# A change to a kernel

A Trainium2 kernel in raw Bass. Each change is traced through the code before it is run; then its result is given, and at the end why.

## The inputs

From the reference program:

~~~python
kernel_name = 'mk_decoder_postln_d1_seqx_r8_f287f1'
~~~

The reference program's inputs, by name, type and shape:

~~~text
x: float32 [32, 64, 128]
ctx_1024: float32 [32, 64, 128]
L0_attn_wq_sem: float32 [128, 64]
L0_attn_wk_sem: float32 [128, 64]
L0_attn_wq_geo: float32 [128, 64]
L0_attn_wk_geo: float32 [128, 64]
L0_attn_wv: float32 [128, 128]
L0_attn_wo: float32 [128, 128]
L0_attn_k_sem_null: float32 [64]
L0_attn_k_geo_null: float32 [64]
L0_attn_v_null: float32 [128]
L0_xattn_Wq: float32 [128, 128]
L0_xattn_bq: float32 [128]
L0_xattn_Wk: float32 [128, 128]
L0_xattn_bk: float32 [128]
L0_xattn_Wv: float32 [128, 128]
L0_xattn_bv: float32 [128]
L0_xattn_Wo: float32 [128, 128]
L0_xattn_bo: float32 [128]
L0_ffn_W1: float32 [8, 128, 512]
L0_ffn_b1: float32 [8, 512]
L0_ffn_W2: float32 [8, 512, 128]
L0_ffn_b2: float32 [8, 128]
L0_ffn_Wr: float32 [128, 8]
L0_ffn_br: float32 [8]
~~~

## The kernel

This version passes the check below. Parts that the changes do not touch are left out, as marked.

~~~python
from contextlib import ExitStack
import numpy as np
import concourse.bass as bass
from concourse import mybir
ALU = mybir.AluOpType
ACT = mybir.ActivationFunctionType
AX = mybir.AxisListType
F32 = mybir.dt.float32
BF16 = mybir.dt.bfloat16
I32 = mybir.dt.int32
U32 = mybir.dt.uint32
P = 128
B, T, D = 32, 64, 128
H, HD = 16, 8
E, F = 8, 512
NT = B * T // P
BPT = P // T
EPS = 1e-5
STRIPS, HPS = 4, 4
FC = F // P
SLOTS = (NT * P + E * (P - 1)) // P
REGION = NT * P + P
ROW = D + 2
# ... lines 24 to 30 stand in the diff
          ("same_pos", T), ("chan8", 8), ("batch_rows", 128), ("batch_tile", 128), ("tap_of", 64),
          ("band", 128), ("batch_ind", 2), ("rev8", 8), ("thresholds", 16), ("upto8", 64), ("region_at", E), ("slot_row", SLOTS),
          ("slot_j", SLOTS), ("minus_half", 16), ("earlier", P)]
COL, _at = {}, 0
for _n, _w in CONSTS:
    COL[_n] = (_at, _at + _w)
# ... lines 37 to 39 left out
class Tile:
    def __init__(self, c, i=None, U=1):
        self.c, self.i, self.U = c, i, U
        self.n = c if i is None else i * U + c
    def __add__(self, k):
        return Tile(self.c + k, self.i, self.U)
    def ring(self, size):
        return self.c % size
    def turn(self, size):
        return self.c // size if self.i is None else self.i * (self.U // size) + self.c // size
# ... lines 50 to 56 left out
def decoder_layer(nc, a, out):
    with ExitStack() as ctx:
        def sb(name, shape, dt=F32):
            return ctx.enter_context(nc.sbuf_tensor(name, shape, dt))
        def sem(name):
            return ctx.enter_context(nc.semaphore(name))
        rows_dram = nc.dram_tensor("token_rows", (E * REGION + P, ROW), F32, kind="Internal").ap()
        ps = ctx.enter_context(nc.psum_tensor("ps", [P, 8, 512], F32))
# ... lines 65 to 71 left out
        w1, w2 = sb("w1", [P, E * F]), sb("w2", [P, E * FC * D])
# ... lines 73 to 76 left out
        def const(name, parts=P):
            lo, hi = COL[name]
            return consts[0:parts, lo:hi]
        ident = const("ident")
# ... lines 81 to 85 left out
        qkT, q_strips, k4 = sb("qkT", [P, 2, 2 * P]), sb("q_strips", [P, 2, STRIPS, P]), sb("k4", [P, 2, 2, BPT, HPS, T])
        v_blocks = sb("v_blocks", [P, 4, BPT * 8 * PAIR])
# ... lines 88 to 92 left out
        y_all, y2_all = sb("y_all", [P, NT, D]), sb("y2_all", [P, NT, D])
# ... lines 94 to 100 left out
        w_taps, w_perm = sb("w_taps", [P, NT * 64]), sb("w_perm", [P, P])
        circ, cw = sb("circ", [P, NT, P]), sb("cw", [P, NT, D])
        x2T = sb("x2T", [P, NT, P])
        rows = sb("rows", [P, NT, ROW])
        lg, lmax, lex = sb("lg", [P, NT, E]), sb("lmax", [P, NT]), sb("lex", [P, NT, E])
        lsum, eqr, first, onehot = sb("lsum", [P, NT]), sb("eqr", [P, NT, E]), sb("first", [P, NT]), sb("onehot", [P, NT, E], BF16)
        slot_f, slot_a, slots = sb("slot_f", [P, NT, E]), sb("slot_a", [P, NT]), sb("slots", [P, NT], U32)
        cnt, over, ntile = sb("cnt", [P, E]), sb("over", [P, E, 16]), sb("ntile", [P, E])
        cnt_i, tmp64, end_t = sb("cnt_i", [P, E], I32), sb("tmp64", [P, E, E]), sb("end_t", [P, E])
# ... lines 110 to 115 stand in the diff
        z, z_stats, z_mv, z_rstd = sb("z", [P, 2, D]), sb("z_stats", [P, 2, 6]), sb("z_mv", [P, 2, 2]), sb("z_rstd", [P, 2, 2])
        z_out = sb("z_out", [P, RING, D])
        S = {name: sem(name) for name in """
            wqk_in consts_in late_consts_in router_in weights_in attn_in x_in0 x_in1 x_in2 x_in3 x_all_in ctxT_in ffn_in ids_in pad_row_in
            mask_ready blocks_clear blocks_zero knull_ready vnull_ready bv_ready wvo_ready bvo_done bvo_ready
            proj_done rope_b_done rope_done v_done qkT_ready null_taken q_ready k4_ready v_ready
            null_done null_sub exp0 exp1 scored0 scored1 used0 used1 max_a0 max_a1 max0 max1 probsT_done0 probsT_done1 probsT_ready
# ... lines 123 to 132 stand in the diff
        x_in = [S[f"x_in{r}"] for r in range(4)]
        def count_first(eng, *values):
            values = [v if isinstance(v, int) else eng.to_reg(v) for v in values]
            eng.wait_ge(S["consts_in"], 16)
            return values if len(values) > 1 else values[0]
        class Experts:
            def __init__(self, eng):
                self.eng = eng
                self.regs = [eng.alloc_register(f"expert{r}") for r in range(RING)]
            def load(self, t):
# ... lines 143 to 148 stand in the diff
        stored = [S[f"out_st{r}"] for r in range(RING)]
        scores_ps = [ps[:, half, :].rearrange("p (h k) -> p h k", k=T) for half in range(2)]
        nullT_ps, wo_ps = ps[0:16, 2, 0:P], ps[:, 2, 128:256]
        probsT_ps = [ps[:, 4 + half, :] for half in range(2)]
        attn_ps, attnT_ps = ps[:, 6, 0:H * (HD + 1)], ps[:, 6, 256:384]
# ... lines 154 to 157 left out
        def _(sp):
            def load_x(t):
                if t.i is not None or t.c >= 4:
                    sp.wait_ge(S["v_done"], t.n - 3)
                sp.dma_start(xT[:, t.ring(4), :], a["xT"][:, bass.ds(t.n * P, P)]).then_inc(x_in[t.ring(4)], 16)
            sp.dma_start(wqk[:, :], a["wqk"]).then_inc(S["wqk_in"], 16)
            load_x(Tile(0))
            sp.dma_start(consts[:, 0:FIRST_CONSTS], a["consts"][:, 0:FIRST_CONSTS]).then_inc(S["consts_in"], 16)
            sp.dma_start(wv[:, :], a["wv"]).then_inc(S["attn_in"], 16)
            load_x(Tile(1))
            sp.dma_start(cols[:, :], a["cols"]).then_inc(S["attn_in"], 16)
            sp.dma_start(vnull_bc[:, :], a["v_null"].partition_broadcast(16)).then_inc(S["attn_in"], 16)
            load_x(Tile(2))
            sp.dma_start(wo[:, :], a["wo"]).then_inc(S["attn_in"], 16)
            load_x(Tile(3))
            sp.dma_start(xattn_w[:, :, :], a["xattn_w"]).then_inc(S["weights_in"], 16)
            sp.dma_start(bo_bc[:, :], a["bo"].partition_broadcast(P)).then_inc(S["weights_in"], 16)
            sp.dma_start(ctxT[:, :], a["ctxT"]).then_inc(S["ctxT_in"], 16)
            sp.dma_start(x_all[:, :, :], a["x"].rearrange("(t p) d -> p t d", p=P)).then_inc(S["x_all_in"], 16)
            sp.dma_start(consts[:, FIRST_CONSTS:], a["consts"][:, FIRST_CONSTS:]).then_inc(S["late_consts_in"], 16)
            sp.dma_start(wr[:, :], a["wr"]).then_inc(S["router_in"], 16)
            sp.dma_start(br_bc[:, :], a["br"].partition_broadcast(P)).then_inc(S["router_in"], 16)
            sp.dma_start(token_ids[:, :], a["token_ids"]).then_inc(S["ids_in"], 16)
            sp.dma_start(pad_row[:, :], a["pad_row"].partition_broadcast(P)).then_inc(S["pad_row_in"], 16)
            sp.wait_ge(S["pad_row_in"], 16)
            sp.dma_start(rows_dram[E * REGION:, :], pad_row[:, :]).then_inc(S["empties_in"], 16)
            with sp.Fori(0, NT // 4 - 1) as i:
                for c in range(4, 8):
                    load_x(Tile(c, i, 4))
            sp.dma_start(w1[:, :], a["w1"]).then_inc(S["ffn_in"], 16)
# ... lines 188 to 196 stand in the diff
            sp.wait_ge(S["cnt_ready"], 1)
            for e in range(E):
# ... lines 199 to 208 stand in the diff
                    load_rows(Tile(c, i, RING), False)
            for n in range(RING + RING * n0, SLOTS):
                load_rows(Tile(n), True)
        @block.gpsimd
        def _(pool):
# ... lines 214 to 220 stand in the diff
                nc.gpsimd.tensor_tensor(ra, ra, rope_b[:, r, :].rearrange("p (h c) -> p h c", c=4), ALU.add).then_inc(S["rope_done"], 1)
# ... lines 222 to 228 stand in the diff
                    strips = slice(2 * half, 2 * half + 2)
                    nc.gpsimd.tensor_tensor(q_strips[rows_h, r, strips, :], qkT[rows_h, r, 0:P].unsqueeze(1).to_broadcast([64, 2, P]),
                                            const("strip")[rows_h, strips].unsqueeze(2).to_broadcast([64, 2, P]), ALU.mult).then_inc(S["k4_ready"], 1)
# ... lines 232 to 244 stand in the diff
                if not static or t.c + 4 < NT:
                    rope_add(t + 4)
            run_steps(pool, attn_step, NT - 3, 4, 1)
            def inverse_std(k, mean_var, g, ready, eps_done, done):
                tiles = slice(4 * g, 4 * g + 4)
                pool.wait_ge(S[ready], 4 * g + 4)
                nc.gpsimd.tensor_scalar(var_eps[:, k, tiles], mean_var[:, tiles, 1], EPS, None, ALU.add).then_inc(S[eps_done], 1)
                pool.wait_ge(S[eps_done], g + 1)
                nc.gpsimd.tensor_tensor(rstd[:, k, tiles], var_eps[:, k, tiles], const("minus_half")[:, tiles], ALU.pow).then_inc(S[done], 1)
            pool.wait_ge(S["k4_ready"], 4 * NT)
            pool.wait_ge(S["ids_in"], 16)
            nc.gpsimd.tensor_copy(rows[:, :, D + 1:D + 2].bitcast(I32).squeeze(2), token_ids[:, :])
# ... lines 257 to 262 stand in the diff
                pool.wait_ge(S["slots_ready"], g + 1)
                pool.wait_ge(S["gate_ready"], g + 1)
# ... lines 265 to 271 stand in the diff
                nc.gpsimd.tensor_tensor(z_rstd[:, r, 1:2], z_rstd[:, r, 0:1], const("minus_half")[:, 0:1], ALU.pow).then_inc(S["z_rs"], 1)
                turn = count_first(pool, t.n + 1)
                pool.wait_ge(S["z_ready"], turn)
                pool.indirect_dma_start(out=out, out_offset=bass.IndirectOffsetOnAxis(ap=z_token[:, q, :].bitcast(U32), axis=0),
                                        in_=z_out[:, q, :], in_offset=None, bounds_check=NT * P - 1,
                                        oob_is_err=False).then_inc(stored[q], 16)
# ... lines 278 to 288 left out
        def _(pe):
            def project(t):
                pe.wait_ge(x_in[t.ring(4)], (t.turn(4) + 1) * 16)
                if t.i is not None or t.c >= 2:
                    pe.wait_ge(S["null_taken"], 1 if t.i is None and t.c == 2 else t.n - 2)
                nc.tensor.matmul(proj_ps, xT[:, t.ring(4), :], wqk[:, :], start=True, stop=True).then_inc(S["proj_done"], 1)
            def turn_qk(t):
                r = t.ring(2)
                pe.wait_ge(S["rope_done"], t.n + 1)
                if t.i is not None or t.c >= 1:
                    pe.wait_ge(S["v_ready"], t.n)
                nc.tensor.transpose(qkT_ps[:, 0:128], roped[:, r, 0:128], ident)
                nc.tensor.transpose(qkT_ps[:, 128:256], roped[:, r, 128:256], ident)
                for b in range(BPT):
                    for half in range(2):
                        last = nc.tensor.matmul(v_ps[64 * half:64 * half + 64, b * P:(b + 1) * P], xT[:, t.ring(4), b * T:(b + 1) * T],
                                                wv[:, :], start=True, stop=True)
                last.then_inc(S["v_done"], 1)
            def scores(t, half):
# ... lines 308 to 310 left out
                if t.i is not None or t.c >= 1:
                    pe.wait_ge(used[half], t.n)
                for s in range(2):
                    for b in range(BPT):
                        last = nc.tensor.matmul(ps[b * T:(b + 1) * T, half, 256 * s:256 * s + 256],
                                                q_strips[:, r, 2 * half + s, b * T:(b + 1) * T],
                                                k4[:, r, half, b, :, :], start=True, stop=True)
                last.then_inc(scored[half], 1)
                if half == 0:
                    pe.wait_ge(S["rope_b_done"], t.n + 3 if t.i is not None else 2 if t.c == 0 else min(t.c + 3, NT))
                    nc.tensor.matmul(null_ps, qkT[:, r, 0:P], knull[:, :], start=True, stop=True).then_inc(S["null_done"], 1)
            def turn_probs(t, half):
                r = t.ring(2)
                pe.wait_ge(exped[half], t.n + 1)
                if half == 0 and (t.i is not None or t.c >= 1):
                    pe.wait_ge(S["probsT_ready"], t.n)
                for c in range(4 * half, 4 * half + 4):
                    last = nc.tensor.transpose(probsT_ps[half][:, (c % 4) * P:(c % 4 + 1) * P], probs[:, r, c * P:(c + 1) * P], ident)
                if half == 1:
                    if t.i is not None or t.c >= 3:
                        pe.wait_ge(S["wo_used"], t.n - 2)
                    last = nc.tensor.transpose(nullT_ps, probs[:, r, H * T:H * T + H], ident)
                last.then_inc(probsT_done[half], 1)
            def mix_values(t):
# ... lines 335 to 337 left out
                if t.i is not None or t.c >= 1:
                    pe.wait_ge(S["attnT_ready"], t.n)
                nc.tensor.matmul(attn_ps, nullT[:, r, :], vnull[:, :], start=True, stop=False, skip_group_check=True)
                for c in range(8):
                    for b in range(BPT):
                        at = PAIR * (8 * b + c)
                        last = nc.tensor.matmul(ps[b * T:(b + 1) * T, 6, PAIR * c:PAIR * (c + 1)], probsT[:, r, c, b * T:(b + 1) * T],
                                                v_blocks[:, t.ring(4), at:at + PAIR], start=False, stop=True, skip_group_check=True)
                last.then_inc(S["attn_done"], 1)
            def turn_attn(t):
                pe.wait_ge(S["attn_ready"], t.n + 1)
                nc.tensor.transpose(attnT_ps, attn[:, t.ring(2), :], ident).then_inc(S["attnT_done"], 1)
            def project_out(t, read):
                pe.wait_ge(S["attnT_ready"], t.n + 1)
                pe.wait_ge(S["probsT_ready"], read.n + 1)
                nc.tensor.matmul(wo_ps, attnT[:, t.ring(2), :], wo[:, :], start=True, stop=True).then_inc(S["wo_done"], 1)
            def context_weights():
                pe.wait_ge(S["weights_in"], 32)
                nc.tensor.matmul(ps[:, 6, 0:128], xattn_w[:, 2, :], xattn_w[:, 3, :], start=True, stop=True)
# ... lines 357 to 369 stand in the diff
                    last = nc.tensor.matmul(ps[:, bank, c * P:(c + 1) * P], ctxT[:, t * P:(t + 1) * P], wvo[:, :],
                                            start=False, stop=True, skip_group_check=True)
                last.then_inc(S["cw_done"], 1)
            pe.wait_ge(S["wqk_in"], 16)
            project(Tile(0))
# ... lines 375 to 379 left out
            turn_qk(Tile(1))
            pe.wait_ge(S["knull_ready"], 1)
            scores(Tile(0), 0)
            scores(Tile(0), 1)
            project(Tile(2))
# ... lines 385 to 395 stand in the diff
                if not static or t.c >= 2:
                    turn_attn(t + -2)
                turn_probs(t, 0)
                if not static or t.c + 1 < NT:
                    scores(t + 1, 1)
# ... lines 401 to 408 left out
                    project(t + 4)
            for n in range(4):
                attn_step(Tile(n), True)
            with pe.Fori(0, (NT - 8) // 4) as i:
                for c in range(4, 8):
# ... lines 414 to 440 stand in the diff
                last.then_inc(S["mix_done"], 1)
            def turn_x2(g):
                for c in range(4):
                    pe.wait_ge(S["x2_ready"], 4 * g + c + 1)
                    last = nc.tensor.transpose(ps[:, 4 + g, c * P:(c + 1) * P], rows[:, 4 * g + c, 0:D], ident)
                last.then_inc(S["x2T_done"], 1)
            def router(g):
                pe.wait_ge(S["x2T_ready"], g + 1)
                for c in range(4):
                    last = nc.tensor.matmul(ps[:, g, c * E:(c + 1) * E], x2T[:, 4 * g + c, :], wr[:, :], start=True, stop=True)
                last.then_inc(S["logits_done"], 1)
            def ranks(g):
# ... lines 453 to 455 left out
                last = nc.tensor.matmul(ranks_ps, tri_b, oh, start=True, stop=False, skip_group_check=True)
                for s in range(1, 4):
                    last = nc.tensor.matmul(ranks_ps[:, E * s:], ones_b, oh[:, 0:E * (4 - s)], start=False, stop=True, skip_group_check=True)
                for t in range(4 * g):
                    last = nc.tensor.matmul(ranks_ps, ones_b, onehot[:, t:t + 1, :].to_broadcast([P, 4, E]),
                                            start=False, stop=True, skip_group_check=True)
                last.then_inc(S["ranks_done"], 1)
# ... lines 463 to 475 left out
            pe.wait_ge(S["slots_ready"], 1)
            for t in range(NT):
                last = nc.tensor.matmul(ps[:, 0, 0:E], ones_b, onehot[:, t, :], start=(t == 0), stop=(t == NT - 1))
            last.then_inc(S["counts_done"], 1)
# ... lines 480 to 483 left out
            def turn_rows(t):
                pe.wait_ge(gathered[t.ring(RING)], (t.turn(RING) + 1) * 16)
                nc.tensor.transpose(gxT_ps(t.ring(2)), g_rows[:, t.ring(RING), 0:D], ident).then_inc(S["gxT_done"], 1)
            def up(t):
# ... lines 488 to 490 left out
                if t.i is not None or t.c >= 2:
                    pe.wait_ge(S["hid_ready"], t.n - 1)
                nc.tensor.matmul(ps[:, r, :], gxT[:, r, :], w1[:, bass.ds(e * F, F)], start=True, stop=True).then_inc(S["up_done"], 1)
                if t.i is not None or t.c + 1 < SLOTS:
                    experts.load(t + 1)
            def turn_hidden(t):
                r = t.ring(2)
                pe.wait_ge(S["gel_ready"], t.n + 1)
                for c in range(FC):
                    last = nc.tensor.transpose(ps[:, 2 + r, c * P:(c + 1) * P], gel[:, r, c * P:(c + 1) * P], ident)
                last.then_inc(S["gelT_done"], 1)
            def down(t, static):
# ... lines 503 to 506 left out
                    pe.wait_ge(S["z_a"], t.n - 1)
                for c in range(FC):
                    last = nc.tensor.matmul(y_ps(r), gelT[:, r, c * P:(c + 1) * P], w2[:, bass.ds(e * (FC * D) + c * D, D)],
                                            start=(c == 0), stop=(c == FC - 1))
                last.then_inc(S["down_done"], 1)
            pe.wait_ge(S["e_ready"], 1)
# ... lines 513 to 518 stand in the diff
            turn_rows(Tile(2))
            up(Tile(1))
            def expert_step(t, static):
                turn_hidden(t)
                if not static or t.c + 2 < SLOTS:
                    up(t + 2)
# ... lines 525 to 536 left out
        def _(act):
            def copy(o, i):
                return nc.scalar.activation(o, i, ACT.Copy)
            def take_probsT(t, half):
                r = t.ring(2)
                act.wait_ge(probsT_done[half], t.n + 1)
                last = copy(probsT[:, r, 4 * half:4 * half + 4, :].rearrange("p a b -> p (a b)"), probsT_ps[half])
# ... lines 544 to 548 left out
            def take_qv(t):
# ... lines 550 to 552 left out
                for half in range(2):
# ... lines 554 to 556 left out
                    last = copy(dst[:, :, half * (HD + 1):half * (HD + 1) + HD], src[:, :, half * HD:half * HD + HD])
                last.then_inc(S["v_ready"], 1)
            def exponent(t, half):
                cols_h = slice(512 * half, 512 * half + 512 + H * half)
                act.wait_ge(used[half], t.n + 1)
                nc.scalar.activation(probs[:, t.ring(2), cols_h], probs[:, t.ring(2), cols_h], ACT.Exp, scale=SCALE).then_inc(exped[half], 1)
            act.wait_ge(S["blocks_zero"], 1)
            def take_group(target, g, bank, done, ready):
                act.wait_ge(S[done], g + 1)
                copy(target[:, 4 * g:4 * g + 4, :].rearrange("p a b -> p (a b)"), ps[:, bank, :]).then_inc(S[ready], 1)
# ... lines 567 to 577 stand in the diff
                take_probsT(t, 0)
                if not static or t.c + 1 < NT:
                    exponent(t + 1, 0)
                take_probsT(t, 1)
                if not static or t.c + 3 < NT:
                    take_qv(t + 3)
                if not static or t.c + 1 < NT:
                    exponent(t + 1, 1)
            for n in range(4):
                attn_step(Tile(n), True)
            with act.Fori(0, (NT - 8) // 4) as i:
                for c in range(4, 8):
                    attn_step(Tile(c, i, 4), False)
            for n in range(NT - 4, NT):
# ... lines 592 to 599 stand in the diff
                nc.scalar.activation(lex[:, tiles, :], lg[:, tiles, :], ACT.Exp).then_inc(S["lex_ready"], 1)
            for g in range(GROUPS):
                take_group(x2T, g, 4 + g, "x2T_done", "x2T_ready")
# ... lines 603 to 608 stand in the diff
            def gelu(t):
                r = t.ring(2)
                act.wait_ge(S["hid_ready"], t.n + 1)
                nc.scalar.activation(gel[:, r, :], hid[:, r, :], ACT.Gelu).then_inc(S["gel_ready"], 1)
            def take_hidden(t):
                r = t.ring(2)
# ... lines 615 to 628 left out
        def _(dve):
            v = nc.vector
            route_step = [0]
            def chained(ins, name="route"):
                route_step[0] += 1
                ins.then_inc(S["route"], 1)
                dve.wait_ge(S["route"], route_step[0])
            def rope(t):
# ... lines 637 to 641 left out
                v.tensor_tensor(ra, main, const("cos8").unsqueeze(1).to_broadcast([P, 2 * H, HD]), ALU.mult)
                for a in (0, 2):
                    last = v.tensor_tensor(rb[:, :, a:a + 2], main[:, :, 2 - a:4 - a],
                                           const("sin4")[:, a:a + 2].unsqueeze(1).to_broadcast([P, 2 * H, 2]), ALU.mult)
                last.then_inc(S["rope_b_done"], 1)
# ... lines 647 to 649 left out
            def subtract_max(t, half):
# ... lines 651 to 660 left out
                v.tensor_tensor(probs[:, r, 512 * half:512 * half + 512].rearrange("p (h k) -> p h k", k=T), scores_ps[half],
                                row_max2[:, r, heads].unsqueeze(2).to_broadcast([P, 8, T]), ALU.subtract).then_inc(used[half], 1)
            def normalize(t):
# ... lines 664 to 668 left out
                v.tensor_tensor(attn[:, r, :].rearrange("p (h w) -> p h w", w=HD), heads[:, :, 0:HD],
                                rden[:, r, :].unsqueeze(2).to_broadcast([P, H, HD]), ALU.mult).then_inc(S["attn_ready"], 1)
            def residual(t):
                y = y_all[:, bass.ds(t.n, 1), :].squeeze(1)
                dve.wait_ge(S["wo_done"], t.n + 1)
                v.tensor_tensor(y, wo_ps, x_all[:, bass.ds(t.n, 1), :].squeeze(1), ALU.add).then_inc(S["wo_used"], 1)
            def statistics(t):
                turn = count_first(dve, t.n + 1)
                dve.wait_ge(S["wo_used"], turn)
                v.bn_stats(stats[:, bass.ds(t.n, 1), :].squeeze(1), y_all[:, bass.ds(t.n, 1), :].squeeze(1)).then_inc(S["y_all_ready"], 1)
            v.memset(v_blocks[:, :, :], 0.0).then_inc(S["blocks_clear"], 1)
            dve.wait_ge(S["blocks_clear"], 1)
            for half in range(2):
                ones_at = v_blocks[64 * half:64 * half + 64, :, :].rearrange("p r (g w) -> p (r g) w", w=PAIR)[:, :, half * (HD + 1) + HD]
                last = v.memset(ones_at, 1.0)
            last.then_inc(S["blocks_zero"], 1)
# ... lines 685 to 687 left out
            for half in range(2):
                other = slice(64 - 64 * half, 128 - 64 * half)
                v.tensor_copy(k4[other, :, half, :, :, :].rearrange("p r b h k -> p r (b h) k"),
                              const("causal")[other, :].unsqueeze(1).unsqueeze(1).to_broadcast([64, 2, BPT * HPS, T]))
                last = v.tensor_copy(q_strips[other, :, 2 * half:2 * half + 2, :].rearrange("p r s (b k) -> p r (s b) k", k=T),
                                     const("same_pos")[other, :].unsqueeze(1).unsqueeze(1).to_broadcast([64, 2, 2 * BPT, T]))
            last.then_inc(S["mask_ready"], 1)
            rope(Tile(1))
            dve.wait_ge(S["attn_in"], 64)
            v.tensor_scalar(knull[:, :], const("head16"), cols[:, 0:1], None, ALU.mult).then_inc(S["knull_ready"], 1)
            vnull_h = vnull[:, :].rearrange("p (h w) -> p h w", w=HD + 1)
            v.tensor_tensor(vnull_h[:, :, 0:HD], ident[0:H, 0:H].unsqueeze(2).to_broadcast([H, H, HD]),
                            vnull_bc[:, :].rearrange("p (h w) -> p h w", w=HD), ALU.mult)
            v.tensor_copy(vnull_h[:, :, HD], ident[0:H, 0:H]).then_inc(S["vnull_ready"], 1)
            v.tensor_scalar(bv_bc[:, :], ident, 0.0, cols[:, 3:4], ALU.mult, ALU.add).then_inc(S["bv_ready"], 1)
# ... lines 703 to 712 left out
            dve.wait_ge(S["late_consts_in"], 16)
            v.tensor_copy(tri_b, const("earlier"))
# ... lines 715 to 738 left out
            def normalized(k, mean_var, source, target, t, done):
                v.tensor_scalar(target, source[:, t, :], mean_var[:, t, 0:1], rstd[:, k, t:t + 1],
                                ALU.subtract, ALU.mult).then_inc(S[done], 1)
            def first_norm(g):
                dve.wait_ge(S["rstd_ready"], g + 1)
                for t in range(4 * g, 4 * g + 4):
                    normalized(0, mv, y_all, y_all[:, t, :], t, "x1_ready")
# ... lines 746 to 751 left out
            residual(Tile(NT - 3))
            statistics(Tile(NT - 3))
            normalize(Tile(NT - 1))
            for n in (NT - 2, NT - 1):
                residual(Tile(n))
# ... lines 757 to 763 stand in the diff
            dve.wait_ge(S["sk_ready"], 1)
            v.tensor_scalar(sqk[:, 0, :], ps[:, 2, 0:B], cols[:, 2:3], 1.0 / (H * T), ALU.add, ALU.mult).then_inc(S["sq_ready"], 1)
            dve.wait_ge(S["sq_ready"], 1)
            v.scalar_tensor_tensor(sqk[:, 2, :], ps[:, 2, B:2 * B], cols[:, 1:2], sqk[:, 0, :], ALU.add, ALU.mult).then_inc(S["prod_ready"], 1)
            dve.wait_ge(S["mean_done"], 1)
# ... lines 769 to 777 left out
            v.tensor_scalar(wsm[:, 2, :], wsm[:, 1, :], wcol[:, 2:3], None, ALU.mult).then_inc(S["w_ready"], 1)
            dve.wait_ge(S["w_ready"], 1)
            v.tensor_tensor(w_tiles[:, :].rearrange("p (t c) -> p t c", c=8), const("batch_tile", B).rearrange("p (t c) -> p t c", c=8),
                            wsm[:, 2, :].unsqueeze(1).to_broadcast([B, NT, 8]), ALU.mult).then_inc(S["wt_ready"], 1)
            dve.wait_ge(S["wtok_done"], 1)
            v.tensor_copy(w_tok[:, :], ps[:, 3, 128:256]).then_inc(S["wtok_ready"], 1)
            dve.wait_ge(S["wtok_ready"], 1)
            taps = w_taps[:, :].rearrange("p (t r c) -> p t r c", r=8, c=8)
            v.tensor_tensor(taps, w_tok[:, :].rearrange("p (t c) -> p t c", c=8).unsqueeze(2).to_broadcast([P, NT, 8, 8]),
                            const("tap_of").rearrange("p (r c) -> p r c", c=8).unsqueeze(1).to_broadcast([P, NT, 8, 8]),
                            ALU.mult).then_inc(S["wtaps"], 1)
# ... lines 789 to 800 stand in the diff
                v.tensor_tensor(y2_all[:, tiles, :], ps[:, 4 + g, :].rearrange("p (t d) -> p t d", d=D), y_all[:, tiles, :],
                                ALU.add).then_inc(S["y2_ready"], 1)
            def second_statistics(g):
                dve.wait_ge(S["y2_ready"], g + 1)
                for t in range(4 * g, 4 * g + 4):
                    v.bn_stats(stats2[:, t, :], y2_all[:, t, :]).then_inc(S["y2_stats"], 1)
# ... lines 807 to 810 left out
            def choose(g):
                tiles = slice(4 * g, 4 * g + 4)
                shape = [P, 4, E]
                lg_g, eqr_g = lg[:, tiles, :], eqr[:, tiles, :]
                dve.wait_ge(S["logits_done"], g + 1)
                v.tensor_tensor(lg_g, ps[:, g, 0:4 * E].rearrange("p (t e) -> p t e", e=E),
                                br_bc[:, :].unsqueeze(1).to_broadcast(shape), ALU.add).then_inc(S["lg_ready"], 1)
# ... lines 818 to 820 left out
                v.tensor_tensor(lg_g, lg_g, lmax[:, tiles].unsqueeze(2).to_broadcast(shape), ALU.subtract).then_inc(S["ld_ready"], 1)
# ... lines 822 to 824 left out
                v.tensor_tensor(eqr_g, eqr_g, const("rev8").unsqueeze(1).to_broadcast(shape), ALU.mult).then_inc(S["eqr_ready"], 1)
# ... lines 826 to 828 left out
                v.tensor_tensor(onehot[:, tiles, :], eqr_g, first[:, tiles].unsqueeze(2).to_broadcast(shape), ALU.is_equal).then_inc(S["onehot_ready"], 1)
# ... lines 830 to 833 left out
            def place(g):
                tiles = slice(4 * g, 4 * g + 4)
                dve.wait_ge(S["ranks_done"], g + 1)
                v.tensor_tensor(slot_f[:, tiles, :], ps[:, g, 64:64 + 4 * E].rearrange("p (t e) -> p t e", e=E),
                                const("region_at").unsqueeze(1).to_broadcast([P, 4, E]), ALU.add).then_inc(S["slot1"], 1)
                dve.wait_ge(S["slot1"], g + 1)
                v.tensor_tensor(slot_f[:, tiles, :], slot_f[:, tiles, :], onehot[:, tiles, :], ALU.mult).then_inc(S["slot2"], 1)
                dve.wait_ge(S["slot2"], g + 1)
# ... lines 842 to 853 stand in the diff
                if g == 2:
                    second_norm(0)
            aggregate(stats2, mv2, GROUPS - 1, "y2_stats", "agg2_ready")
            second_norm(1)
            dve.wait_ge(S["router_in"], 32)
# ... lines 859 to 868 left out
            dve.wait_ge(S["counts_done"], 1)
            v.tensor_copy(cnt_i[:, :], ps[:, 0, 0:E]).then_inc(S["cnt_ready"], 1)
            chained(v.tensor_copy(cnt[:, :], ps[:, 0, 0:E]))
            chained(v.tensor_tensor(over[:, :, :], cnt[:, :].unsqueeze(2).to_broadcast([P, E, 16]),
                                    const("thresholds").unsqueeze(1).to_broadcast([P, E, 16]), ALU.is_gt))
            chained(v.tensor_reduce(ntile[:, :], over[:, :, :], AX.X, ALU.add))
            v.tensor_scalar(jump[:, :], ntile[:, :], float(-P), float(REGION), ALU.mult, ALU.add)
            chained(v.tensor_tensor(tmp64[:, :, :], const("upto8").rearrange("p (a b) -> p a b", b=E),
                                    ntile[:, :].unsqueeze(1).to_broadcast([P, E, E]), ALU.mult))
            chained(v.tensor_reduce(end_t[:, :], tmp64[:, :, :], AX.X, ALU.add))
            chained(v.tensor_tensor(ge[:, :, :], const("slot_j").unsqueeze(2).to_broadcast([P, SLOTS, E]),
                                    end_t[:, :].unsqueeze(1).to_broadcast([P, SLOTS, E]), ALU.is_ge))
            chained(v.tensor_tensor(jumps[:, :, :], ge[:, :, :], jump[:, :].unsqueeze(1).to_broadcast([P, SLOTS, E]), ALU.mult))
            chained(v.tensor_reduce(row_f[:, :], jumps[:, :, :], AX.X, ALU.add))
            chained(v.tensor_tensor(row_f[:, :], row_f[:, :], const("slot_row"), ALU.add))
            v.tensor_scalar(row_at[:, :], row_f[:, :], float(E * REGION), None, ALU.min).then_inc(S["row_at_ready"], 1)
# ... lines 885 to 888 left out
            def add_b1(t):
# ... lines 890 to 892 left out
                v.tensor_tensor(hid[:, r, :], ps[:, r, :], b1_bc[:, bass.ds(e * F, F)], ALU.add).then_inc(S["hid_ready"], 1)
                if t.i is not None or t.c + 1 < SLOTS:
                    experts.load(t + 1)
            def combine(t, static):
                e = experts.of(t)
                r, q = t.ring(2), t.ring(RING)
                if not static or t.c >= RING:
                    dve.wait_ge(stored[q], t.turn(RING) * 16)
                dve.wait_ge(S["down_done"], t.n + 1)
                v.tensor_tensor(z[:, r, :], ps[:, 6 + r, 0:D], b2_bc[:, bass.ds(e * D, D)], ALU.add).then_inc(S["z_a"], 1)
                dve.wait_ge(S["z_a"], t.n + 1)
                dve.wait_ge(gathered[q], (t.turn(RING) + 1) * 16)
                v.scalar_tensor_tensor(z[:, r, :], z[:, r, :], g_rows[:, q, D:D + 1], g_rows[:, q, 0:D], ALU.mult, ALU.add).then_inc(S["row_used"], 1)
                v.tensor_copy(z_token[:, q, :], g_rows[:, q, D + 1:D + 2].bitcast(I32)).then_inc(S["token_taken"], 1)
            def finish(t, static):
                r, q = t.ring(2), t.ring(RING)
                dve.wait_ge(S["z_rs"], t.n + 1)
                v.tensor_scalar(z_out[:, q, :], z[:, r, :], z_mv[:, r, 0:1], z_rstd[:, r, 1:2], ALU.subtract, ALU.mult).then_inc(S["z_ready"], 1)
            def z_statistics(t):
                r = t.ring(2)
                turn = count_first(dve, t.n + 1)
                dve.wait_ge(S["row_used"], turn)
                v.bn_stats(z_stats[:, r, :], z[:, r, :]).then_inc(S["z_st"], 1)
                turn = count_first(dve, t.n + 1)
                dve.wait_ge(S["z_st"], turn)
# ... lines 918 to 942 left out
def shape_constants():
    c = {}
    p = np.arange(P)
    c["ident"] = np.eye(P)
# ... lines 947 to 954 left out
    c["batch_rows"] = (p[:, None] % BPT == p[None] // T)
    c["batch_tile"] = (p[:, None] // BPT == p[None] // 8)
    c["tap_of"] = ((p[:, None, None] - np.arange(8)[None, :, None]) % 8 == np.arange(8)[None, None]).reshape(P, 64)
    c["band"] = (p[:, None] // T == p[None] // T) & ((p[:, None] - p[None]) % T < 8)
    c["batch_ind"] = (p[:, None] // T == np.arange(BPT)[None])
    c["rev8"] = np.broadcast_to(8 - np.arange(8)[None], (P, 8))
    c["thresholds"] = np.broadcast_to(P * np.arange(16)[None], (P, 16))
    c["region_at"] = np.broadcast_to(REGION * np.arange(E)[None], (P, E))
# ... lines 963 to 966 left out
    c["minus_half"] = np.full((P, 16), -0.5)
    c["causal"] = np.where(np.arange(T)[None] <= (p % T)[:, None], 0.0, -1e30)
    c["earlier"] = p[:, None] < p[None]
    f32 = np.concatenate([c[n].astype(np.float32) for n, _ in CONSTS], 1)
# ... lines 971 to 974 left out
def kernel(**inputs):
# ... lines 976 to 986 left out
    arrays = {
# ... lines 988 to 994 left out
        "w1": g[M + "W1"].transpose(1, 0, 2).reshape(P, E * F),
# ... lines 996 to 1000 left out
    aps = {k: nc.dram_tensor("in_" + k, v.shape, mybir.dt.from_np(v.dtype), kind="ExternalInput").ap() for k, v in arrays.items()}
# ... lines 1002 to 1005 left out
~~~

## The check

Each version is built for the chip and then run in the instruction-level simulator with its race detector on. The run must end, and the outputs must be finite and agree with the reference within bounds. A version can fail by a data race, a semaphore race, a deadlock, NaN or inf, wrong values, a read of memory that it has not written, or a refusal by the build. The simulator fills memory that was never written with NaN and refuses most reads of bytes that still belong to an earlier tile. The race detector takes semaphore waits and drains, with what follows from them, as order. Queue order serves between TensorE's matmuls and transposes, except in the row-tile case below; on another engine it does not order a compute instruction's write after an earlier compute instruction's read, whatever the distance. It also counts as data races, when nothing orders them, two engines on one PSUM bank and 32-partition quadrant, reads included; two matmuls from different row tiles of one tiling mode into one bank and quadrant; and two Pool instructions in which different Q7 cores both read or both write the same 16 partitions, the cores being counted from each operand's start partition. A wait on an engine's compute instruction covers its earlier compute instructions. Most reads of SBUF or PSUM bytes last written under another tensor's name are refused, padding included.

## Change 1, to the kernel above

~~~diff
--- before.py
+++ after.py
@@ -24,7 +24,6 @@
 NO_TOKEN = 1 << 20
 SCALE = 0.5
 RING = 6
-CW_BANK = (4, 5, 6, 4)
 GROUPS = NT // 4
 PAIR = 2 * (HD + 1)
 CONSTS = [("ident", 128), ("cos8", 8), ("sin4", 4), ("strip", 4), ("strip_head", 4), ("head16", 16), ("causal", T),
@@ -110,6 +109,7 @@
         jump, jumps, row_f, row_at = sb("jump", [P, E]), sb("jumps", [P, SLOTS, E]), sb("row_f", [P, SLOTS]), sb("row_at", [P, SLOTS], I32)
         ge = sb("ge", [P, SLOTS, E])
         e_f, e_i = sb("e_f", [P, SLOTS]), sb("e_i", [P, SLOTS], I32)
+        gelu_first = sb("gelu_first", [P, 1])
         g_rows = sb("g_rows", [P, RING, ROW])
         z_token = sb("z_token", [P, RING, 1], I32)
         gxT, hid, gel, gelT = sb("gxT", [P, 2, P]), sb("hid", [P, 2, F]), sb("gel", [P, 2, F]), sb("gelT", [P, 2, F])
@@ -123,10 +123,10 @@
             attn_done attn_r attn_ready attnT_done attnT_ready wo_done wo_used y_ready y_stats y_all_ready
             agg_ready eps_ready rstd_ready x1_ready sums_ready sumT_ready sqk_done sk_ready sq_ready prod_ready
             mean_done m_max m_sub m_exp m_sum m_rec w_ready wt_ready wtok_done wtok_ready wtaps wperm_ready
-            cw_done cw_ready circ_ready mix_done y2_ready y2_stats agg2_ready
+            cw_done cw_ready circ_ready circ_rest_ready mix_done y2_ready y2_stats agg2_ready
             eps2_ready rstd2_ready x2_ready x2T_done x2T_ready logits_done
             lg_ready lmax_ready ld_ready lex_ready lsum_ready gate_ready eq_ready eqr_ready first_ready onehot_ready
-            ranks_done counts_done slot1 slot2 slot3 slots_ready cnt_ready row_at_ready empties_in route scattered
+            ranks_done counts_done slot1 slot2 slot3 slots_ready cnt_ready row_at_ready empties_in route scattered scattered_last
             ge_ready ef_ready e_ready gathered0 gathered1 gathered2 gathered3 gathered4 gathered5 token_taken gxT_done gxT_ready up_done hid_ready gel_ready
             gelT_done gelT_ready down_done z_a z_b z_st z_agg z_eps z_rs z_ready row_used out_st0 out_st1 out_st2 out_st3 out_st4 out_st5
         """.split()}
@@ -143,6 +143,12 @@
                 self.eng.reg_load(self.regs[t.ring(RING)], e_i[0:1, bass.ds(t.n, 1)])
             def of(self, t):
                 return nc.snap(self.regs[t.ring(RING)], min_val=0, max_val=E - 1)
+        def circulants(engine, g):
+            shape = [P, 4, 16, 8]
+            engine.tensor_tensor(circ[:, 4 * g:4 * g + 4, :].rearrange("p t (a r) -> p t a r", r=8),
+                                 const("band").rearrange("p (a r) -> p a r", r=8).unsqueeze(1).to_broadcast(shape),
+                                 w_perm[:, :].rearrange("p (t r) -> p t r", r=8)[:, 4 * g:4 * g + 4, :].unsqueeze(2).to_broadcast(shape),
+                                 ALU.mult).then_inc(S["circ_ready" if g == 0 else "circ_rest_ready"], 1)
         scored, used, max_a, maxed, exped = ([S[f"{k}{half}"] for half in range(2)] for k in ("scored", "used", "max_a", "max", "exp"))
         probsT_done = [S["probsT_done0"], S["probsT_done1"]]
         gathered = [S[f"gathered{r}"] for r in range(RING)]
@@ -188,9 +194,9 @@
             sp.dma_start(w2[:, :], a["w2"]).then_inc(S["ffn_in"], 16)
             sp.dma_start(b1_bc[:, :], a["b1"].partition_broadcast(P)).then_inc(S["ffn_in"], 16)
             sp.dma_start(b2_bc[:, :], a["b2"].partition_broadcast(P)).then_inc(S["ffn_in"], 16)
-            def load_rows(t, static):
+            def load_rows(t, static, row=None):
                 r = t.ring(RING)
-                row = sp.value_load(row_at[0:1, bass.ds(t.n, 1)], min_val=0, max_val=E * REGION)
+                row = sp.value_load(row_at[0:1, bass.ds(t.n, 1)], min_val=0, max_val=E * REGION) if row is None else row
                 if not static or t.c >= RING:
                     sp.wait_ge(S["token_taken"], t.n - (RING - 1))
                 sp.dma_start(g_rows[:, r, :], rows_dram[bass.ds(row, P), :]).then_inc(gathered[r], 16)
@@ -199,10 +205,12 @@
                 count = sp.value_load(cnt_i[0:1, e:e + 1], min_val=0, max_val=NT * P)
                 sp.dma_start(rows_dram[bass.ds(count + e * REGION, P), :], pad_row[:, :]).then_inc(S["empties_in"], 16)
             sp.wait_ge(S["row_at_ready"], 1)
+            first_rows = [sp.value_load(row_at[0:1, n:n + 1], min_val=0, max_val=E * REGION) for n in range(RING)]
             sp.wait_ge(S["empties_in"], 16 * (E + 1))
-            sp.wait_ge(S["scattered"], 16 * NT)
+            sp.wait_ge(S["scattered"], 16 * (NT - 4))
+            sp.wait_ge(S["scattered_last"], 16 * 4)
             for n in range(RING):
-                load_rows(Tile(n), True)
+                load_rows(Tile(n), True, first_rows[n])
             n0 = (SLOTS - RING) // RING
             with sp.Fori(0, n0) as i:
                 for c in range(RING, 2 * RING):
@@ -214,7 +222,7 @@
             def rope_add(t):
                 turn, blocks = count_first(pool, t.n + 1, t.n * 4)
                 pool.wait_ge(S["rope_b_done"], turn)
-                if t.i is not None or t.c >= 1:
+                if t.i is not None or t.c >= 2:
                     pool.wait_ge(S["k4_ready"], blocks)
                 r = t.ring(2)
                 ra = roped[:, r, :].rearrange("p (h c) -> p h c", c=HD)[:, :, 0:4]
@@ -222,7 +230,7 @@
             def qk_blocks(t):
                 turn = count_first(pool, t.n + 1)
                 pool.wait_ge(S["qkT_ready"], turn)
-                pool.wait_ge(S["rope_done"], turn)
+                pool.wait_ge(S["rope_done"], 2 if t.i is None and t.c == 0 else turn)
                 r = t.ring(2)
                 for half in range(2):
                     rows_h = slice(64 * half, 64 * half + 64)
@@ -232,13 +240,13 @@
                     src = qkT[rows_h, r, P:2 * P].rearrange("p (b k) -> p b k", b=BPT).unsqueeze(2).to_broadcast([64, BPT, HPS, T])
                     m = const("strip_head")[rows_h, :].unsqueeze(1).unsqueeze(3).to_broadcast([64, BPT, HPS, T])
                     nc.gpsimd.tensor_tensor(k4[rows_h, r, half, :, :, :], src, m, ALU.mult).then_inc(S["k4_ready"], 1)
-            def fill(n):
-                rope_add(Tile(n))
-                if n == 0:
-                    pool.wait_ge(S["mask_ready"], 1)
-                qk_blocks(Tile(n))
-            for n in range(3):
-                fill(n)
+            rope_add(Tile(0))
+            rope_add(Tile(1))
+            pool.wait_ge(S["mask_ready"], 1)
+            qk_blocks(Tile(0))
+            qk_blocks(Tile(1))
+            rope_add(Tile(2))
+            qk_blocks(Tile(2))
             rope_add(Tile(3))
             def attn_step(t, static):
                 qk_blocks(t + 3)
@@ -257,6 +265,9 @@
             pool.wait_ge(S["late_consts_in"], 16)
             for g in range(GROUPS):
                 inverse_std(0, mv, g, "agg_ready", "eps_ready", "rstd_ready")
+            pool.wait_ge(S["wperm_ready"], 1)
+            for g in range(1, GROUPS):
+                circulants(nc.gpsimd, g)
             for g in range(GROUPS):
                 inverse_std(1, mv2, g, "agg2_ready", "eps2_ready", "rstd2_ready")
             for g in range(GROUPS):
@@ -265,7 +276,7 @@
                 for t in range(4 * g, 4 * g + 4):
                     pool.indirect_dma_start(out=rows_dram, out_offset=bass.IndirectOffsetOnAxis(ap=slots[:, t:t + 1], axis=0),
                                             in_=rows[:, t, :], in_offset=None, bounds_check=E * REGION - 1,
-                                            oob_is_err=False).then_inc(S["scattered"], 16)
+                                            oob_is_err=False).then_inc(S["scattered" if g < GROUPS - 1 else "scattered_last"], 16)
             def finish_tile(t, static):
                 r, q = t.ring(2), t.ring(RING)
                 pool.wait_ge(S["z_eps"], t.n + 1)
@@ -357,13 +368,11 @@
                 pe.wait_ge(S["bv_ready"], 1)
                 nc.tensor.matmul(ps[:, 6, 128:256], bv_bc[:, :], xattn_w[:, 3, :], start=True, stop=True).then_inc(S["bvo_done"], 1)
             def context(g):
-                bank = CW_BANK[g]
+                bank = 4 + g
                 if g == 0:
                     pe.wait_ge(S["ctxT_in"], 16)
                     pe.wait_ge(S["wvo_ready"], 1)
                     pe.wait_ge(S["bvo_ready"], 1)
-                if g == 3:
-                    pe.wait_ge(S["cw_ready"], 1)
                 nc.tensor.matmul(ps[:, bank, :], ident, bvo[:, :].unsqueeze(1).to_broadcast([P, 4, P]), start=True, stop=False, skip_group_check=True)
                 for c in range(4):
                     t = 4 * g + c
@@ -385,11 +394,8 @@
             context(0)
             turn_qk(Tile(2))
             project(Tile(3))
-            context(1)
-            context(2)
-            context(3)
             pe.wait_ge(S["vnull_ready"], 1)
-            pe.wait_ge(S["cw_ready"], GROUPS)
+            pe.wait_ge(S["cw_ready"], 1)
             def attn_step(t, static):
                 if not static or t.c + 1 < NT:
                     scores(t + 1, 0)
@@ -414,27 +420,39 @@
                     attn_step(Tile(c, i, 4), False)
             for n in range(NT - 4, NT):
                 attn_step(Tile(n), True)
+            def sums(g):
+                for t in range(4 * g, 4 * g + 4):
+                    pe.wait_ge(S["x1_ready"], t + 1)
+                    last = nc.tensor.matmul(ps[:, 0, BPT * t:BPT * (t + 1)], y_all[:, t, :], const("batch_ind"), start=True, stop=True)
+                last.then_inc(S["sums_ready"], 1)
+            pe.wait_ge(S["late_consts_in"], 16)
+            sums(0)
             turn_attn(Tile(NT - 2))
             mix_values(Tile(NT - 1))
             pe.wait_ge(S["wo_used"], NT - 2)
             project_out(Tile(NT - 2), Tile(NT - 1))
+            sums(1)
             turn_attn(Tile(NT - 1))
+            sums(2)
             pe.wait_ge(S["wo_used"], NT - 1)
             project_out(Tile(NT - 1), Tile(NT - 1))
-            pe.wait_ge(S["late_consts_in"], 16)
-            for t in range(NT):
-                pe.wait_ge(S["x1_ready"], t + 1)
-                last = nc.tensor.matmul(ps[:, 0, BPT * t:BPT * (t + 1)], y_all[:, t, :], const("batch_ind"), start=True, stop=True)
-            last.then_inc(S["sums_ready"], 1)
+            sums(3)
             pe.wait_ge(S["sumT_ready"], 1)
             nc.tensor.matmul(ps[:, 2, 0:B], xattn_w[:, 1, :], sumT[:, 0, :], start=True, stop=True)
             nc.tensor.matmul(ps[:, 2, B:2 * B], xattn_w[:, 0, :], sumT[:, 1, :], start=True, stop=True).then_inc(S["sqk_done"], 1)
             pe.wait_ge(S["prod_ready"], 1)
             nc.tensor.matmul(ps[0:B, 3, 0:8], sqk[:, 2, :], const("chan8"), start=True, stop=True).then_inc(S["mean_done"], 1)
+            context(1)
             pe.wait_ge(S["wt_ready"], 1)
             nc.tensor.matmul(ps[:, 3, 128:256], const("batch_rows", B), w_tiles[:, :], start=True, stop=True).then_inc(S["wtok_done"], 1)
+            context(2)
+            context(3)
             for g in range(GROUPS):
-                pe.wait_ge(S["circ_ready"], g + 1)
+                pe.wait_ge(S["cw_ready"], g + 1)
+                if g == 0:
+                    pe.wait_ge(S["circ_ready"], 1)
+                else:
+                    pe.wait_ge(S["circ_rest_ready"], g)
                 for c in range(4):
                     t = 4 * g + c
                     last = nc.tensor.matmul(ps[:, 4 + g, c * P:(c + 1) * P], circ[:, t, :], cw[:, t, :], start=True, stop=True)
@@ -513,6 +531,9 @@
             pe.wait_ge(S["ffn_in"], 64)
             experts = Experts(pe)
             experts.load(Tile(0))
+            pe.wait_ge(S["scattered"], 16 * (NT - 4))
+            for _ in range(5):
+                nc.tensor.matmul(ps[:, 7, :], ident, w1[:, 0:512], start=True, stop=True)
             turn_rows(Tile(0))
             turn_rows(Tile(1))
             up(Tile(0))
@@ -567,11 +588,9 @@
             take_qv(Tile(0))
             take_qv(Tile(1))
             exponent(Tile(0), 0)
-            take_group(cw, 0, CW_BANK[0], "cw_done", "cw_ready")
+            take_group(cw, 0, 4, "cw_done", "cw_ready")
             exponent(Tile(0), 1)
             take_qv(Tile(2))
-            for g in range(1, GROUPS):
-                take_group(cw, g, CW_BANK[g], "cw_done", "cw_ready")
             def attn_step(t, static):
                 if not static or t.c >= 2:
                     take_attnT(t + -2)
@@ -592,8 +611,11 @@
                 attn_step(Tile(n), True)
             take_attnT(Tile(NT - 2))
             take_attnT(Tile(NT - 1))
+            act.wait_ge(S["late_consts_in"], 16)
             act.wait_ge(S["m_sub"], 1)
             nc.scalar.activation(wsm[:, 1, :], wsm[:, 0, :], ACT.Exp).then_inc(S["m_exp"], 1)
+            for g in range(1, GROUPS):
+                take_group(cw, g, 4 + g, "cw_done", "cw_ready")
             def exp_logits(g):
                 tiles = slice(4 * g, 4 * g + 4)
                 act.wait_ge(S["ld_ready"], g + 1)
@@ -603,6 +625,7 @@
                 if g >= 1:
                     exp_logits(g - 1)
             exp_logits(GROUPS - 1)
+            nc.scalar.activation(gelu_first[:, :], const("minus_half")[:, 0:1], ACT.Gelu)
             def take_rows(t):
                 act.wait_ge(S["gxT_done"], t.n + 1)
                 copy(gxT[:, t.ring(2), :], ps[:, 4 + t.ring(2), 0:P]).then_inc(S["gxT_ready"], 1)
@@ -757,7 +780,7 @@
                 statistics(Tile(n))
             aggregate(stats, mv, GROUPS - 1, "y_all_ready", "agg_ready")
             first_norm(GROUPS - 1)
-            dve.wait_ge(S["sums_ready"], 1)
+            dve.wait_ge(S["sums_ready"], GROUPS)
             v.tensor_copy(sumT[:, 1, :], ps[:, 0, 0:B]).then_inc(S["sumT_ready"], 1)
             v.tensor_scalar(cols[:, 1:3], cols[:, 1:3], float(T), None, ALU.mult).then_inc(S["sk_ready"], 1)
             dve.wait_ge(S["sqk_done"], 1)
@@ -789,12 +812,7 @@
             dve.wait_ge(S["wtaps"], 1)
             v.tensor_reduce(w_perm[:, :].rearrange("p (t r) -> p t r", r=8), taps, AX.X, ALU.add).then_inc(S["wperm_ready"], 1)
             dve.wait_ge(S["wperm_ready"], 1)
-            def circulants(g):
-                shape = [P, 4, 16, 8]
-                v.tensor_tensor(circ[:, 4 * g:4 * g + 4, :].rearrange("p t (a r) -> p t a r", r=8),
-                                const("band").rearrange("p (a r) -> p a r", r=8).unsqueeze(1).to_broadcast(shape),
-                                w_perm[:, :].rearrange("p (t r) -> p t r", r=8)[:, 4 * g:4 * g + 4, :].unsqueeze(2).to_broadcast(shape),
-                                ALU.mult).then_inc(S["circ_ready"], 1)
+            circulants(v, 0)
             def second_sum(g):
                 dve.wait_ge(S["mix_done"], g + 1)
                 tiles = slice(4 * g, 4 * g + 4)
@@ -842,12 +860,8 @@
                 v.tensor_reduce(slot_a[:, tiles], slot_f[:, tiles, :], AX.X, ALU.add).then_inc(S["slot3"], 1)
                 dve.wait_ge(S["slot3"], g + 1)
                 v.tensor_copy(slots[:, tiles], slot_a[:, tiles]).then_inc(S["slots_ready"], 1)
-            circulants(0)
-            circulants(1)
             for g in range(GROUPS):
                 second_sum(g)
-                if g + 2 < GROUPS:
-                    circulants(g + 2)
                 if g >= 1:
                     aggregate(stats2, mv2, g - 1, "y2_stats", "agg2_ready")
                 second_statistics(g)
~~~

### Trace

1. Hunks in order.
- `CW_BANK` goes; `gelu_first` [P,1] is added, with semaphores `circ_rest_ready` and `scattered_last`.
- `circulants(engine, g)` becomes shared: DVE does g=0, Pool g=1..3.
- SP loads six row registers early; the `scattered` wait splits into 192 and 64.
- Pool fill: `rope_add(1)` moves before `qk_blocks(0)`, with changed waits.
- PE: `context(g)` uses bank 4+g, and 1..3 move late. `sums(g)` is split over the attention tail (bank 0). `mix` waits on `cw_ready`, `circ_ready`, `circ_rest_ready`. Five matmuls into bank 7 are added.
- ACT: the cw copies for 1..3 move after `m_exp`; a Gelu on `minus_half` and a `late_consts_in` wait are added.
- DVE: `sums_ready` is awaited at 4; three `circulants` calls are removed.

2. Pool fill. NT=16. Does dropping `k4_ready` >= 4 before `rope_add(Tile(1))` lose an order? `roped` and `rope_b` use ring 2, so tile 1 touches slot 1 and tile 0 slot 0. The Q7 rule matters too: `qk_blocks` half 1 starts at partition 64, so cores 0-3 serve 64..127, whereas `rope_add` covers all 128 from partition 0. Now no `qk_blocks` lies before `rope_add(1)`. `qk_blocks(0)` waits for `rope_done` >= 2, so both adds are finished. `qk_blocks(1)` waits for 2, `rope_add(2)` for `k4_ready` >= 8 (two tiles of four increments), `qk_blocks(2)` for `rope_done` 3, `rope_add(3)` for 12. In the loop, `qk_blocks(t+3)` waits for t.n+4 as before. The different core mappings are always separated.

3. Can `rope_done` >= 2 before `qk_blocks(0)` deadlock? It needs DVE `rope(Tile(1))`, hence `project(1)`. PE's lines 375-379 are left out; `project(Tile(1))` must lie there, before the printed `turn_qk(Tile(1))`. Its own waits are only x_in, since c < 2. `turn_qk(0)` needs `rope_done` 1, given by `rope_add(0)`, which stands first on Pool. `scores(Tile(0), 0)`, which uses the k4 blocks, comes after `turn_qk(Tile(1))`. DVE's `rope(Tile(1))` follows `mask_ready` and none of its printed waits needs k4. No cycle shows. The counter `rope_done` is raised by Pool alone.

4. `context(0)` and the early waits. `context(0)` writes bank 4; ACT copies it with `take_group(cw, 0, 4, ...)`; PE waits for `cw_ready` >= 1 before `attn_step`, whose `turn_probs` writes bank 4. Banks 5 and 6 no longer hold early context data. `bvo_ready`, awaited in `context(0)`, still covers the read of bank 6. The copy follows `exponent(Tile(0), 0)`, fed by `scores(0,0)`, which PE issues before that wait. Closed.

5. `sums(0)` before `mix_values(NT-1)`: is it a deadlock? It waits for `x1_ready` 1..4, from `first_norm(0)`. `first_norm` is defined just above left-out lines 746-751, and the printed tail calls only `first_norm(GROUPS - 1)`; since the passing code needs `x1_ready` 16, groups 0..2 must be called in 746-751, before `residual(Tile(NT - 3))`. They need `rstd_ready`, from Pool after `k4_ready` 64 and `agg_ready` 4, 8, 12, that is statistics of tiles up to 11. None needs `mix_values(15)`. `sums(1)` and `sums(2)` are met likewise. `sums(3)` needs `first_norm(3)`, which needs `residual(15)`, so `wo_done` 16; the last `project_out` stands before `sums(3)` on PE. Closed.

6. Bank 0 under `sums(0)`. DVE's last read is `subtract_max(15, 0)`, signalled by `used0` 16; `exponent(15,0)` waits for it and `turn_probs(15,0)` waits for `exped[0]` 16, on PE before the sums. DVE reads the sums only after `sums_ready` >= 4, one increment per group. Columns 2t..2t+1 are disjoint and nothing accumulates.

7. Late contexts. `context(1)` writes bank 5: ACT's last read is `take_probsT(15,1)`; `project_out(15)` waited for `probsT_ready` 16 (its increment is left out, but the same signal lets `mix_values` read probsT). `context(2)` writes bank 6: DVE's read ends with `attn_ready` 16 (awaited by `turn_attn`), ACT's with `attnT_ready` 16 (awaited by `project_out`). `context(3)` writes bank 7: the printed lines do not name the tensors there in the attention phase, but anything of projection or qk/v kind was consumed before `exponent(15,1)`, which PE awaited. `ctxT`, `wvo`, `bvo` are tensors of their own.

8. ACT and PE crossing: ACT does `m_exp`, then waits for `cw_done` 2, 3, 4. PE gives 2 after `mean_done`, then waits for `wt_ready`, which needs `m_exp`, already issued by ACT. Then `context(2)` and `context(3)` follow, with no wait of their own. `mix` g waits for `cw_ready` g+1, so ACT's read of bank 4+g ends before the matmul overwrites it. No cycle.

9. Circulants. Pool waits for `wperm_ready`, so `w_perm` is written; `band` is covered by the earlier `late_consts_in` wait. All operands are SBUF with three free dims, the same rank as `k4` in `qk_blocks` on Pool. Pool writes circ[4..15], DVE circ[0..3]. PE awaits `circ_ready` 1, then `circ_rest_ready` 1, 2, 3, each raised by one engine. Pool blocks on `wperm_ready` only after `rstd_ready` 4 is issued; wperm needs nothing later from Pool. All partitions start at 0, like its Pool neighbours.

10. Scatter. Groups 0..2 are 12 DMAs, 192; group 3 gives 64. SP waits for both totals, the full count each; this matters since the Trainium skill's DMA page says intermediate values prove nothing about which bytes landed. PE's wait for 192 also equals the total. Those scatters need `slots_ready` 1..3 and `gate_ready`, with no PE work behind that wait.

11. Row preload: the six loads come after `row_at_ready`, and `load_rows` uses them for n=0..5 only; SLOTS=23, n0=2, and the rest load as before. The number of register loads is unchanged, though six live longer; the register budget is not shown.

12. Warm-up matmuls: [128,512] fp32 fills exactly bank 7. w1 is covered by `ffn_in` 64. The last earlier reader of bank 7 is `take_group(x2T, 3, 7)`, and `router(3)` awaited `x2T_ready` 4. The later `down(1)` writes bank 7 with start on PE itself, in queue order at full row height. DVE reads only after `down_done`. Could leftover sums reach an output? `start=(c == 0)` overwrites them.

13. `gelu_first`: written once, never read; its source is covered by ACT's new wait. It is four bytes per partition.

14. Weighing: no step ended in a failure. The riskiest access is `context(1..3)` over banks 5-7 late, closed by `probsT_ready` and `attnT_ready` in `project_out` and by the `cw_ready` g+1 wait before the mix. What remains open is left-out lines: placement of `first_norm(0..2)` and the register budget. The forecast is a pass.

Verdict before the run: it passes the check (chance of passing: 86 in 100).

### Result

The version passed the check.

## Why change 1 passed

A near version failed with a semaphore race:

~~~text
SemaphoreRace: PE (I-1910) waits for semaphore $214 scattered >= 224, which can be met by Pool (I-718) (incremented it to 16), Pool (I-721) (incremented it to 32), Pool (I-724) (incremented it to 48), Pool (I-727) (incremented it to 64), Pool (I-732) (incremented it to 80), Pool (I-735) (incremented it to 96), Pool (I-738) (incremented it to 112), Pool (I-741) (incremented it to 128), Pool (I-746) (incremented it to 144), Pool (I-749) (incremented it to 160), Pool (I-752) (incremented it to 176), Pool (I-755) (incremented it to 192), Pool (I-760) (incremented it to 208), Pool (I-763) (incremented it to 224) and also by Pool (I-724) (incremented it to 48), Pool (I-727) (incremented it to 64), [cut]
~~~

From that version to this one:

~~~diff
--- before.py
+++ after.py
@@ -127,5 +127,5 @@
             eps2_ready rstd2_ready x2_ready x2T_done x2T_ready logits_done
             lg_ready lmax_ready ld_ready lex_ready lsum_ready gate_ready eq_ready eqr_ready first_ready onehot_ready
-            ranks_done counts_done slot1 slot2 slot3 slots_ready cnt_ready row_at_ready empties_in route scattered
+            ranks_done counts_done slot1 slot2 slot3 slots_ready cnt_ready row_at_ready empties_in route scattered scattered_last
             ge_ready ef_ready e_ready gathered0 gathered1 gathered2 gathered3 gathered4 gathered5 token_taken gxT_done gxT_ready up_done hid_ready gel_ready
             gelT_done gelT_ready down_done z_a z_b z_st z_agg z_eps z_rs z_ready row_used out_st0 out_st1 out_st2 out_st3 out_st4 out_st5
@@ -208,5 +208,6 @@
             first_rows = [sp.value_load(row_at[0:1, n:n + 1], min_val=0, max_val=E * REGION) for n in range(RING)]
             sp.wait_ge(S["empties_in"], 16 * (E + 1))
-            sp.wait_ge(S["scattered"], 16 * NT)
+            sp.wait_ge(S["scattered"], 16 * (NT - 4))
+            sp.wait_ge(S["scattered_last"], 16 * 4)
             for n in range(RING):
                 load_rows(Tile(n), True, first_rows[n])
@@ -276,5 +277,5 @@
                     pool.indirect_dma_start(out=rows_dram, out_offset=bass.IndirectOffsetOnAxis(ap=slots[:, t:t + 1], axis=0),
                                             in_=rows[:, t, :], in_offset=None, bounds_check=E * REGION - 1,
-                                            oob_is_err=False).then_inc(S["scattered"], 16)
+                                            oob_is_err=False).then_inc(S["scattered" if g < GROUPS - 1 else "scattered_last"], 16)
             def finish_tile(t, static):
                 r, q = t.ring(2), t.ring(RING)
@@ -531,6 +532,6 @@
             experts = Experts(pe)
             experts.load(Tile(0))
-            pe.wait_ge(S["scattered"], 16 * (NT - 2))
-            for _ in range(2):
+            pe.wait_ge(S["scattered"], 16 * (NT - 4))
+            for _ in range(5):
                 nc.tensor.matmul(ps[:, 7, :], ident, w1[:, 0:512], start=True, stop=True)
             turn_rows(Tile(0))
~~~

The easiest place to break was PE's new wait before the five matmuls into bank 7. Pool issues sixteen scatters of 16 each. In the passing version groups 0 to 2 raise `scattered` (12 × 16 = 192) and group 3 raises `scattered_last` (4 × 16 = 64). PE's `pe.wait_ge(S["scattered"], 16 * (NT - 4))` therefore asks for 192, all that the semaphore ever receives, and SP waits for both full totals. Only one set of increments meets each wait.

In the near version all sixteen scatters raised `scattered`, and PE waited for `16 * (NT - 2)`, which is 224 of 256. The message says that 224 can be met by the fourteen increments from I-718 to I-763, and also by a set that starts at I-724; the rest is cut, so that the second set takes in later scatters is likely. DMAs from one queue have no fixed completion order, as the Trainium skill's DMA page says: a partial count does not tell which bytes landed. The rule that decides is the message's: a wait must not be met by different increments. The matmul count, two against five, does not bear on it. PE's wait served timing; SP's full waits guard the rows that are gathered.

On a chip. No chip run of this version is shown, and a pass in the simulator leaves that open.

The trace in hindsight. The deciding step is 10: 192 is the whole of `scattered`, 64 the whole of `scattered_last`, and the full count is what matters. That is the real risk and the line that closes it.

12 × 16 = 192, 4 × 16 = 64, and n0 = (23 − 6) // 6 = 2 fit the code. SLOTS = (2048 + 1016) // 128 = 23.

Step 14 ranks the late contexts as the riskiest access, though step 10's wait was the one a near version broke. Steps 3, 5 and 7 rested on left-out lines; step 11 left the register budget open. The pass settles for the checker the placing of `first_norm`, bank 7's earlier use and the register budget.

To carry over. When a wait is added on a semaphore that several DMAs raise, check that every increment it does not count is ordered after the wait or after the increments it counts; otherwise give the later DMAs a semaphore of their own.
